# A change to a kernel

A Trainium2 kernel in Tile. Each change is traced through the code before it is run; then its result is given, and at the end why.

## The inputs

From the reference program:

~~~python
kernel_name = 'mk_hybrid_d1_jaxref_r8_484a71'
~~~

The reference program's inputs, by name, type and shape:

~~~text
L0_attn_a_x: float32 [4, 256, 512]
L0_attn_a_w_attn: float32 [1536, 512]
L0_attn_a_w_proj: float32 [512, 512]
L0_attn_a_adapter_wte: float32 [10, 512]
L0_attn_a_gating: float32 [1]
L0_attn_b_in_proj_w: float32 [18560, 512]
L0_attn_b_conv_w: float32 [10240, 1, 4]
L0_attn_b_conv_b: float32 [10240]
L0_attn_b_dt_bias: float32 [128]
L0_attn_b_A_log: float32 [128]
L0_attn_b_D: float32 [128]
L0_attn_b_norm_w: float32 [8192]
L0_attn_b_out_w: float32 [512, 8192]
L0_ffn_weight: float32 [512, 512]
L0_ffn_bias: float32 [512]
L0_ffn_centroids: float32 [64, 512]
L0_ffn_assignments: int32 [512]
~~~

## The kernel

This version passes the check below. Parts that the changes do not touch are left out, as marked.

~~~python
from contextlib import ExitStack
import numpy as np
import concourse.bass as bass
import concourse.tile as tile
# ... lines 5 to 10 stand in the diff
AX = mybir.AxisListType
PSUM = bass.MemoryType.PSUM
DRAM = bass.MemoryType.DRAM
P = 128
B, L, C = 4, 256, 512
NT = B * L
TT = NT // P
KC = C // P
NH, HD = 32, 16
NA = 10
H, PD, N, G = 128, 64, 128, 8
INTER = H * PD
NB = INTER // P
GB = NB // G
NCL = 64
EPS = 1e-5
COLS = {}
_at = 0
for _name, _w in (
    ("ident", 128), ("tri", 384), ("neg", 128), ("fold", 128), ("dup", 128),
    ("rq", 256), ("rk", 256), ("bdk", 4), ("bdv", 128), ("idx", 1),
):
    COLS[_name] = (_at, _at + _w)
    _at += _w
NCOL = _at
NCOL_KEEP = COLS["tri"][1]
def constants():
    c = np.zeros((P, NCOL), np.float32)
    def put(name, v):
# ... lines 40 to 47 stand in the diff
    put("dup", (slot & (r[:, None] % 32 == r[None, :] % 16)).astype(np.float32))
    theta = (
        np.float32(1.0)
        / np.float32(10000.0) ** (np.arange(0, HD, 2, dtype=np.float32) / np.float32(HD))
    ).astype(np.float32)
    angle = np.outer(np.arange(L, dtype=np.float32), theta).astype(np.float32)
    cos, sin = np.cos(angle).T, np.sin(angle).T
    table = np.tile(np.concatenate([cos, cos, -sin, sin], 0), (4, 1)).astype(np.float32)
    put("rq", table * np.float32(0.25))
    put("rk", table)
    put("bdk", (r[:, None] // 32 == np.arange(4)[None, :]).astype(np.float32))
    put("bdv", (np.arange(80)[:, None] // NA == r[None, :] // HD).astype(np.float32))
    put("idx", r[:, None].astype(np.float32))
    return c
@with_exitstack
def hybrid_kernel(
    ctx: ExitStack,
    tc: tile.TileContext,
    x_in, cst, wq, wk, wv, wte, wproj, gating,
    win, wdt, wout, nw, cw, cb, dskip, dtb, alog,
    ffw, ffb, cent, asg, out,
):
# ... lines 70 to 79 stand in the diff
        load(x[:, t, :], xv[:, t, :])
    load(con, cst[:, :NCOL_KEEP])
    ident = con[:, : COLS["ident"][1]]
# ... lines 83 to 97 stand in the diff
            ts = range(half * 4, half * 4 + 4)
            hs = slice(half * 4, half * 4 + 4)
            for t in ts:
                st = ln.tile([P, 6], F32, name="st")
                nc.vector.bn_stats(st, x[:, t, :])
                nc.vector.bn_aggr(mv[:, t, :], st)
            nc.scalar.activation(rstd[:, hs], mv[:, hs, 1], AF.Sqrt, bias=eps)
            nc.vector.reciprocal(rstd[:, hs], rstd[:, hs])
            for t in ts:
                xn = ln.tile([P, C], F32, name="xn")
                nc.vector.tensor_scalar(
                    xn, x[:, t, :], mv[:, t, 0:1], rstd[:, t : t + 1], ALU.subtract, ALU.mult
                )
# ... lines 111 to 117 stand in the diff
            w1 = pool("a_w", 1)
            wk_ = pool("a_qkv", 1)
            p2 = pool("a2", 2)
            p3 = pool("a3", 3)
            ps = pool("a_m", 2, space=PSUM)
            ps_s = pool("a_s", 3, space=PSUM)
            ps_t = pool("a_t", 2, space=PSUM)
            ps_y = pool("a_y", 1, space=PSUM)
            acon = w1.tile([P, NCOL - NCOL_KEEP], F32, name="acon")
            load(acon, cst[:, NCOL_KEEP:])
            col = lambda name: acon[:, COLS[name][0] - NCOL_KEEP : COLS[name][1] - NCOL_KEEP]
            wq_s = w1.tile([P, KC, 2 * C], F32, name="wq_s")
            wk_s = w1.tile([P, KC, 2 * C], F32, name="wk_s")
            wv_s = w1.tile([P, KC, C], F32, name="wv_s")
            wp_s = w1.tile([P, KC, C], F32, name="wp_s")
            wte_s = w1.tile([P, KC, 80], F32, name="wte_s")
            gate_s = w1.tile([P, 1], F32, name="gate_s")
            load(wte_s, wte)
            load(wk_s, wk)
            load(wv_s, wv)
# ... lines 138 to 151 stand in the diff
                    nc.tensor.matmul(
                        pk[:, blk, :], wk_s[:, k, blk * P : (blk + 1) * P], wte_s[:, k, :NA],
                        start=(k == 0), stop=(k == KC - 1),
                    )
            ak = w1.tile([P, 8, NA], F32, name="ak")
            nc.vector.tensor_copy(ak, pk)
            pk2 = ps.tile([P, 8, NA], F32, name="pk2", tag="m")
            nc.tensor.matmul(
                pk2.rearrange("p b a -> p (b a)"), col("dup"), ak.rearrange("p b a -> p (b a)"),
                start=True, stop=True,
            )
            akbd = w1.tile([P, 8, 4, NA], F32, name="akbd")
            nc.vector.tensor_copy(ak, pk2)
            nc.vector.tensor_tensor(
                akbd,
                ak.unsqueeze(2).to_broadcast([P, 8, 4, NA]),
                col("bdk").unsqueeze(1).unsqueeze(3).to_broadcast([P, 8, 4, NA]),
                ALU.mult,
            )
            pv = ps.tile([80, C], F32, name="pv", tag="m")
            for k in range(KC):
                nc.tensor.matmul(
                    pv, wte_s[:, k, :], wv_s[:, k, :], start=(k == 0), stop=(k == KC - 1)
                )
            avbd = w1.tile([80, 4, P], F32, name="avbd")
            nc.vector.tensor_tensor(
                avbd,
                pv.rearrange("p (s c) -> p s c", s=4),
# ... lines 180 to 186 stand in the diff
                toks = slice(hb * 512, hb * 512 + 512)
                qs = wk_.tile([P, 8, 512], F32, name="qs")
                kr = wk_.tile([P, 8, 512], F32, name="kr")
                v = wk_.tile([P, 4, C], F32, name="v")
                for blk in range(8):
                    pq = ps.tile([P, 512], F32, name="pq", tag="m")
                    for k in range(KC):
                        nc.tensor.matmul(
                            pq, wk_s[:, k, blk * P : (blk + 1) * P], xnT[:, k, toks],
                            start=(k == 0), stop=(k == KC - 1),
                        )
                    kc = p2.tile([P, 512], F32, name="kc")
                    nc.vector.tensor_tensor(
                        kc.rearrange("p (b t) -> p b t", b=2),
                        pq.rearrange("p (b t) -> p b t", b=2), rk, ALU.mult,
                    )
                    pq = ps.tile([P, 512], F32, name="pq", tag="m")
                    for k in range(KC):
                        nc.tensor.matmul(
                            pq, wq_s[:, k, blk * P : (blk + 1) * P], xnT[:, k, toks],
                            start=(k == 0), stop=(k == KC - 1),
                        )
                    nc.vector.tensor_tensor(
                        qs[:, blk, :].rearrange("p (b t) -> p b t", b=2),
                        pq.rearrange("p (b t) -> p b t", b=2), rq, ALU.mult,
                    )
                    pf = ps.tile([P, 512], F32, name="pf", tag="m")
                    nc.tensor.matmul(pf, col("fold"), kc, start=True, stop=True)
                    nc.scalar.copy(kr[:, blk, :], pf)
                for tt in range(4):
                    t = hb * 4 + tt
                    pq = ps.tile([P, 512], F32, name="pq", tag="m")
                    for k in range(KC):
                        nc.tensor.matmul(
                            pq, xnT[:, k, t * P : (t + 1) * P], wv_s[:, k, :],
                            start=(k == 0), stop=(k == KC - 1),
                        )
                    nc.scalar.copy(v[:, tt, :], pq)
                state = {}
                def begin(tt):
                    pa = ps.tile([P, NH, NA], F32, name="pa", tag="m")
# ... lines 228 to 234 left out
                    nm = p2.tile([P, NH], F32, name="nm")
                    nc.vector.tensor_reduce(nm, pa, AX.X, ALU.max, negate=True)
                    ea = p2.tile([P, NH, NA], F32, name="ea")
                    nc.vector.tensor_tensor(
                        ea, pa, nm.unsqueeze(2).to_broadcast([P, NH, NA]), ALU.add
                    )
                    nc.scalar.activation(ea, ea, AF.Exp, scale=float(4.0 / np.sqrt(np.float32(C))))
                    sa = p2.tile([P, NH], F32, name="sa")
                    nc.vector.tensor_reduce(sa, ea, AX.X, ALU.add)
                    nc.vector.reciprocal(sa, sa)
                    nc.vector.tensor_scalar(sa, sa, gate_s, None, ALU.mult)
                    nc.vector.tensor_tensor(
                        ea, ea, sa.unsqueeze(2).to_broadcast([P, NH, NA]), ALU.mult
                    )
                    pt = ps.tile([80, 4, P], F32, name="pt", tag="m")
# ... lines 250 to 255 left out
                    rs = p2.tile([P, NH], F32, name="rs")
                    state[tt] = {"paT": paT, "rs": rs}
                def scores(tt, heads):
                    b, it = divmod(tt, 2)
                    n = P * (it + 1)
                    nh = len(heads)
                    sc = ps_s.tile([P, nh, n], F32, name="sc", tag="sc")
                    for u, h in enumerate(heads):
                        blk, s = divmod(h, 4)
                        rows = slice(32 * s, 32 * s + 32)
                        nc.tensor.matmul(
                            sc[:, u, :],
                            qs[rows, blk, tt * P : (tt + 1) * P],
                            kr[rows, blk, b * L : b * L + n],
                            start=True, stop=True,
                        )
                    nc.vector.tensor_tensor(
                        sc[:, :, n - P :], sc[:, :, n - P :],
                        col("neg").unsqueeze(1).to_broadcast([P, nh, P]), ALU.add,
                    )
                    nm = p3.tile([P, nh], F32, name="nmx", tag="nmx")
                    nc.vector.tensor_reduce(nm, sc, AX.X, ALU.max, negate=True)
                    e = p3.tile([P, nh, n], F32, name="e", tag="e")
                    rs = state[tt]["rs"]
                    for u, h in enumerate(heads):
                        nc.scalar.activation(
                            e[:, u, :], sc[:, u, :], AF.Exp, bias=nm[:, u : u + 1],
                            accum_out=rs[:, h : h + 1],
                        )
                    return e
# ... lines 286 to 297 left out
                def weigh(tt, heads, eT, first):
                    b, it = divmod(tt, 2)
                    if first:
                        state[tt]["y"] = ps_y.tile([P, C], F32, name="py", tag="py")
                    py = state[tt]["y"]
                    for u, h in enumerate(heads):
                        for jt in range(it + 1):
                            nc.tensor.matmul(
                                py[:, h * HD : (h + 1) * HD],
# ... lines 307 to 310 left out
                def end(tt):
                    t = hb * 4 + tt
                    st = state.pop(tt)
                    ry = p2.tile([P, NH], F32, name="ry")
                    nc.vector.reciprocal(ry, st["rs"])
                    y = p2.tile([P, C], F32, name="y")
                    nc.vector.tensor_tensor(
                        y.rearrange("p (h d) -> p h d", h=NH),
                        st["y"].rearrange("p (h d) -> p h d", h=NH),
                        ry.unsqueeze(2).to_broadcast([P, NH, HD]), ALU.mult,
                    )
                    pa = ps.tile([P, C], F32, name="pya", tag="m")
# ... lines 323 to 327 left out
                    nc.vector.tensor_tensor(y, y, pa, ALU.add)
                    tr = ps.tile([P, KC, P], F32, name="tr", tag="m")
                    for k in range(KC):
                        nc.tensor.transpose(tr[:, k, :], y[:, k * P : (k + 1) * P], ident)
                    yT = p2.tile([P, KC, P], F32, name="yT")
                    nc.scalar.copy(yT, tr)
                    po = ps.tile([P, C], F32, name="po", tag="m")
                    for k in range(KC):
                        nc.tensor.matmul(
                            po, yT[:, k, :], wp_s[:, k, :], start=(k == 0), stop=(k == KC - 1)
                        )
                    nc.vector.tensor_tensor(x[:, t, :], x[:, t, :], po, ALU.add)
                todo = []
                for tt in range(4):
# ... lines 342 to 345 left out
                    for i, heads in enumerate(sets):
                        todo.append((tt, heads, i == 0, i == len(sets) - 1))
                es_, eTs = {}, {}
                for i in range(len(todo) + 3):
                    if i < len(todo):
                        tt, heads, first, last = todo[i]
                        if first:
                            begin(tt)
                        es_[i] = scores(tt, heads)
                    if 2 <= i < len(todo) + 2:
                        tt, heads, first, last = todo[i - 2]
                        eTs[i - 2] = turn(tt, heads, es_.pop(i - 2))
                    if i >= 3:
                        tt, heads, first, last = todo[i - 3]
                        weigh(tt, heads, eTs.pop(i - 3), first)
                        if last:
                            end(tt)
    def ffn(final):
        with ExitStack() as es:
            pool = lambda name, bufs, **kw: es.enter_context(tc.tile_pool(name=name, bufs=bufs, **kw))
            w1 = pool("f1", 1)
            p2 = pool("f2", 2)
# ... lines 368 to 374 stand in the diff
            cnt = ps_c.tile([NCL, P], F32, name="cnt", tag="cnt")
# ... lines 376 to 390 stand in the diff
                e = p2.tile([P, NCL], F32, name="fe")
                se = p2.tile([P, 1], F32, name="fse")
                nc.scalar.activation(e, pl, AF.Exp, bias=nm, scale=10.0, accum_out=se)
                nc.vector.reciprocal(se, se)
                nc.vector.tensor_scalar(hits[:, t, :], e, se, 0.01, ALU.mult, ALU.is_gt)
                nc.vector.tensor_reduce(qsel[:, t : t + 1], hits[:, t, :], AX.X, ALU.max)
                nc.vector.tensor_tensor(dense[:, t, :], pd, ffb_s, ALU.add)
            for t in range(TT):
                nc.tensor.matmul(
                    cnt, hits[:, t, :], ones, start=(t == 0), stop=(t == TT - 1)
                )
            csel = w1.tile([NCL, P], F32, name="csel")
            nc.vector.tensor_scalar(csel, cnt, 0.5, None, ALU.is_gt)
            pr = ps.tile([P, C], F32, name="pr", tag="m")
            nc.tensor.matmul(pr, csel, onehot, start=True, stop=True)
            rsel = w1.tile([P, C], F32, name="rsel")
            nc.vector.tensor_copy(rsel, pr)
            ov = out.rearrange("(t p) c -> p t c", p=P)
            for t in range(TT):
                nc.vector.scalar_tensor_tensor(
                    dense[:, t, :], dense[:, t, :], qsel[:, t : t + 1], rsel, ALU.mult, ALU.mult
                )
                if final:
                    nc.vector.tensor_tensor(dense[:, t, :], x[:, t, :], dense[:, t, :], ALU.add)
                    load(ov[:, t, :], dense[:, t, :])
                else:
                    nc.gpsimd.tensor_tensor(x[:, t, :], x[:, t, :], dense[:, t, :], ALU.add)
    def mixer():
# ... lines 419 to 446 stand in the diff
            cw_s = w1.tile([P, NB + 2 * G, 4], F32, name="cw_s")
            load(cw_s, cw)
            cb_s = w1.tile([P, NB + 2 * G], F32, name="cb_s")
            load(cb_s, cb)
            nw_s = w1.tile([P, NB], F32, name="nw_s")
# ... lines 452 to 471 stand in the diff
                nc.vector.scalar_tensor_tensor(e, v, -1.0, v, ALU.mult, ALU.min)
                nc.scalar.activation(e, e, AF.Exp)
                lg = dp.tile([P, NT], F32, name="dl")
                nc.scalar.activation(lg, e, AF.Ln, bias=ones[:, 0:1])
                s = dp.tile([P, NT], F32, name="dsr")
                nc.vector.tensor_scalar(s, e, 1.0 / 3.0, -0.5, ALU.mult, ALU.add)
                nc.vector.tensor_tensor(s, s, e, ALU.mult)
                nc.vector.scalar_tensor_tensor(s, s, 1.0, e, ALU.add, ALU.mult)
                nc.vector.tensor_tensor(s, s, lg, ALU.subtract)
                nc.vector.scalar_tensor_tensor(s, e, 0.01, s, ALU.is_lt, ALU.mult)
                nc.vector.tensor_tensor(lg, lg, s, ALU.add)
                dt = dp.tile([P, NT], F32, name="ddt")
                nc.vector.scalar_tensor_tensor(dt, v, 0.0, lg, ALU.max, ALU.add)
                nc.vector.tensor_scalar(dt, dt, 0.0, None, ALU.max)
                da = dp.tile([P, NT], F32, name="dda")
                nc.vector.tensor_scalar(da, dt, a_s, -1.0, ALU.mult, ALU.mult)
                nc.vector.memset(s, 1.0)
                nc.vector.memset(s.rearrange("p (c i) -> p c i", i=P)[:, :, 0:1], 0.0)
                cum = dp.tile([P, NT], F32, name="dcum")
                nc.vector.tensor_tensor_scan(cum, s, da, 0.0, ALU.mult, ALU.add)
                load(cumd, cum)
# ... lines 493 to 513 stand in the diff
                nc.scalar.activation(
                    acc, pp, AF.Identity, bias=cb_s[:, ch : ch + 1], scale=cw_s[:, ch, 3:4]
                )
                av = acc.rearrange("p (b t) -> p b t", b=B)
                pv = pp.rearrange("p (b t) -> p b t", b=B)
                for tap in range(3):
                    d = 3 - tap
                    nc.vector.scalar_tensor_tensor(
# ... lines 522 to 568 stand in the diff
                    hs = slice(half * 4, half * 4 + 4)
                    tr = ps.tile([P, 4, P], F32, name="trx", tag="m")
# ... lines 571 to 670 stand in the diff
    ffn(True)
def arrange(inputs):
    f = {k[3:]: np.asarray(v) for k, v in inputs.items()}
    def turned(w):
        return np.ascontiguousarray(w.T.reshape(-1, P, w.shape[0]).transpose(1, 0, 2))
    wa = f["attn_a_w_attn"]
    r = np.arange(2 * C)
    head, d = r // 32, r % 32
# ... lines 679 to 692 stand in the diff
        "cst": constants(),
        "wq": turned(wa[:C][slots]),
        "wk": turned(wa[C : 2 * C][slots]),
        "wv": turned(wa[2 * C :]),
        "wte": turned(wte),
        "wproj": turned(f["attn_a_w_proj"]),
        "gating": f["attn_a_gating"].reshape(1, 1),
        "win": win,
        "wdt": turned(wi[(2 * NB + 2 * G) * P :]),
        "wout": wo,
        "nw": f["attn_b_norm_w"].reshape(NB, P).T,
        "cw": cw,
        "cb": f["attn_b_conv_b"].reshape(-1, P).T,
        "dskip": np.repeat(f["attn_b_D"], PD).reshape(NB, P).T,
        "dtb": f["attn_b_dt_bias"].reshape(H, 1),
        "alog": f["attn_b_A_log"].reshape(H, 1),
        "ffw": turned(f["ffn_weight"]),
        "ffb": f["ffn_bias"].reshape(1, C),
        "cent": turned(f["ffn_centroids"]),
        "asg": f["ffn_assignments"].reshape(1, C),
    }
    return {k: np.ascontiguousarray(v) for k, v in a.items()}
def kernel(**inputs):
# ... lines 716 to 719 left out
    for name, a in arrange(inputs).items():
        arrays[f"in_{name}_dram"] = a
        args.append(
            nc.dram_tensor(
                f"in_{name}_dram", a.shape, mybir.dt.from_np(a.dtype), kind="ExternalInput"
            ).ap()
        )
    args.append(nc.dram_tensor("out_0_dram", (NT, C), F32, kind="ExternalOutput").ap())
# ... lines 728 to 730 left out
    return r.results[0]["out_0_dram"].reshape(B, L, C)
~~~

## The check

Each version is built for the chip and then run in the instruction-level simulator with its race detector on. The run must end, and the outputs must be finite and agree with the reference within bounds. A version can fail by a data race, a semaphore race, a deadlock, NaN or inf, wrong values, a read of memory that it has not written, or a refusal by the build. The simulator fills memory that was never written with NaN and refuses most reads of bytes that still belong to an earlier tile. Tile gives a tile its slot at its first write; tiles of one tag take their slots in the order in which the code first writes them, while other ready work may be reordered; a deadlock over slots is found when the kernel is built.

## Change 1, to the kernel above

~~~diff
--- before.py
+++ after.py
@@ -5,6 +5,7 @@
 from concourse import mybir
 from concourse._compat import with_exitstack
 F32 = mybir.dt.float32
+F32R = mybir.dt.float32r
 I32 = mybir.dt.int32
 AF = mybir.ActivationFunctionType
 ALU = mybir.AluOpType
@@ -40,8 +41,8 @@
         c[: v.shape[0], COLS[name][0] : COLS[name][1]] = v
     r = np.arange(P)
     put("ident", np.eye(P, dtype=np.float32))
-    upper = (r[None, :] >= r[:, None]).astype(np.float32) * 0.25
-    put("tri", np.concatenate([upper, np.full((P, P), 0.25, np.float32), upper], 1))
+    upper = (r[None, :] >= r[:, None]).astype(np.float32)
+    put("tri", np.concatenate([upper, upper, np.ones((P, P), np.float32)], 1))
     put("neg", np.where(r[None, :] > r[:, None], -1e30, 0.0).astype(np.float32))
     slot = r[:, None] // 32 == r[None, :] // 32
     put("fold", (slot & (r[:, None] % 16 == r[None, :] % 16)).astype(np.float32))
@@ -70,10 +71,8 @@
     nc = tc.nc
     load = nc.sync.dma_start
     keep = ctx.enter_context(tc.tile_pool(name="keep", bufs=1))
-    ln = ctx.enter_context(tc.tile_pool(name="ln", bufs=2))
     dram = ctx.enter_context(tc.tile_pool(name="dram", bufs=1, space=DRAM))
     x = keep.tile([P, TT, C], F32, name="x")
-    xnT = keep.tile([P, KC, NT], F32, name="xnT")
     con = keep.tile([P, NCOL_KEEP], F32, name="con")
     xv = x_in.rearrange("(t p) c -> p t c", p=P)
     for t in range(TT):
@@ -83,15 +82,21 @@
     tri = con[:, COLS["tri"][0] : COLS["tri"][1]]
     eps = keep.tile([P, 1], F32, name="eps")
     nc.vector.memset(eps, EPS)
-    eps4 = keep.tile([P, 1], F32, name="eps4")
-    nc.vector.memset(eps4, 4 * EPS)
     ones = keep.tile([P, P], F32, name="ones")
     nc.vector.memset(ones, 1.0)
-    ffw_s = keep.tile([P, KC, C], F32, name="ffw_s")
-    cent_s = keep.tile([P, KC, NCL], F32, name="cent_s")
-    ffb_s = keep.tile([P, C], F32, name="ffb_s")
-    onehot = keep.tile([NCL, C], F32, name="onehot")
-    def layernorm(ps):
+    def split(hl, v):
+        nc.scalar.copy(hl[0], v)
+        nc.vector.tensor_tensor(hl[1], v, hl[0].bitcast(F32), ALU.subtract)
+    def mm3(o, ls, rs):
+        n = len(ls)
+        for k in range(n):
+            (lh, ll), (rh, rl) = ls[k], rs[k]
+            nc.tensor.matmul(o, lh, rh, start=(k == 0), stop=False)
+            nc.tensor.matmul(o, lh, rl, start=False, stop=False)
+            nc.tensor.matmul(o, ll, rh, start=False, stop=(k == n - 1))
+    def layernorm(ps, xs):
+        es = ExitStack()
+        ln = es.enter_context(tc.tile_pool(name="ln", bufs=2))
         mv = ln.tile([P, TT, 2], F32, name="mv")
         rstd = ln.tile([P, TT], F32, name="rstd")
         for half in range(2):
@@ -111,7 +116,12 @@
                 tr = ps.tile([P, KC, P], F32, name="tr", tag="m")
                 for k in range(KC):
                     nc.tensor.transpose(tr[:, k, :], xn[:, k * P : (k + 1) * P], ident)
-                nc.scalar.copy(xnT[:, :, t * P : (t + 1) * P], tr)
+                ts_ = slice(t * P, (t + 1) * P)
+                if len(xs) == 1:
+                    nc.scalar.copy(xs[0][:, :, ts_], tr)
+                else:
+                    split([v[:, :, ts_] for v in xs], tr)
+        es.close()
     def attention():
         with ExitStack() as es:
             pool = lambda name, bufs, **kw: es.enter_context(tc.tile_pool(name=name, bufs=bufs, **kw))
@@ -138,14 +148,6 @@
             load(wq_s, wq)
             load(gate_s, gating.to_broadcast([P, 1]))
             load(wp_s, wproj)
-            load(cent_s, cent)
-            load(ffw_s, ffw)
-            load(ffb_s, ffb.to_broadcast([P, C]))
-            asg_i = w1.tile([NCL, C], I32, name="asg_i")
-            load(asg_i, asg.to_broadcast([NCL, C]))
-            asg_f = w1.tile([NCL, C], F32, name="asg_f")
-            nc.vector.tensor_copy(asg_f, asg_i)
-            nc.vector.tensor_scalar(onehot, asg_f, col("idx")[:NCL], None, ALU.is_equal)
             pk = ps.tile([P, 8, NA], F32, name="pk", tag="m")
             for blk in range(8):
                 for k in range(KC):
@@ -180,7 +182,8 @@
                 col("bdv")[:80].unsqueeze(1).to_broadcast([80, 4, P]),
                 ALU.mult,
             )
-            layernorm(ps)
+            xnT = w1.tile([P, KC, NT], F32, name="xnT")
+            layernorm(ps, [xnT])
             rq = col("rq").unsqueeze(1).to_broadcast([P, 2, L])
             rk = col("rk").unsqueeze(1).to_broadcast([P, 2, L])
             for hb in range(2):
@@ -368,7 +371,25 @@
             ps = pool("f_m", 3, space=PSUM)
             ps_l = pool("f_l", 2, space=PSUM)
             ps_c = pool("f_c", 1, space=PSUM)
-            layernorm(ps)
+            ffb_s = w1.tile([P, C], F32, name="ffb_s")
+            load(ffb_s, ffb.to_broadcast([P, C]))
+            idx_s = w1.tile([NCL, 1], F32, name="idx_s")
+            load(idx_s, cst[:NCL, COLS["idx"][0] : COLS["idx"][1]])
+            asg_i = w1.tile([NCL, C], I32, name="asg_i")
+            load(asg_i, asg.to_broadcast([NCL, C]))
+            onehot = w1.tile([NCL, C], F32, name="onehot")
+            nc.vector.tensor_copy(onehot, asg_i)
+            nc.vector.tensor_scalar(onehot, onehot, idx_s, None, ALU.is_equal)
+            xs = [w1.tile([P, KC, NT], F32R, name=f"fx{i}") for i in range(2)]
+            raw = w1.tile([P, KC, C], F32, name="ffw_r")
+            load(raw, ffw)
+            fw = [w1.tile([P, KC, C], F32R, name=f"ffw{i}") for i in range(2)]
+            split(fw, raw)
+            rawc = w1.tile([P, KC, NCL], F32, name="cent_r")
+            load(rawc, cent)
+            ce = [w1.tile([P, KC, NCL], F32R, name=f"cent{i}") for i in range(2)]
+            split(ce, rawc)
+            layernorm(ps, xs)
             hits = w1.tile([P, TT, NCL], F32, name="hits")
             qsel = w1.tile([P, TT], F32, name="qsel")
             dense = w1.tile([P, TT, C], F32, name="dense")
@@ -376,15 +397,11 @@
             for t in range(TT):
                 rows = slice(t * P, (t + 1) * P)
                 pl = ps_l.tile([P, NCL], F32, name="pl", tag="pl")
-                for k in range(KC):
-                    nc.tensor.matmul(
-                        pl, xnT[:, k, rows], cent_s[:, k, :], start=(k == 0), stop=(k == KC - 1)
-                    )
+                mm3(pl, [[v[:, k, rows] for v in xs] for k in range(KC)],
+                    [[v[:, k, :] for v in ce] for k in range(KC)])
                 pd = ps.tile([P, C], F32, name="pd", tag="m")
-                for k in range(KC):
-                    nc.tensor.matmul(
-                        pd, xnT[:, k, rows], ffw_s[:, k, :], start=(k == 0), stop=(k == KC - 1)
-                    )
+                mm3(pd, [[v[:, k, rows] for v in xs] for k in range(KC)],
+                    [[v[:, k, :] for v in fw] for k in range(KC)])
                 nm = p2.tile([P, 1], F32, name="fnm")
                 nc.vector.tensor_reduce(nm, pl, AX.X, ALU.max, negate=True)
                 nc.vector.tensor_scalar(nm, nm, 10.0, None, ALU.mult)
@@ -419,28 +436,29 @@
         with ExitStack() as es:
             pool = lambda name, bufs, **kw: es.enter_context(tc.tile_pool(name=name, bufs=bufs, **kw))
             w1 = pool("m1", 1)
-            pw = pool("mw", 4)
+            pw = pool("mw", 3)
             ps = pool("m_m", 2, space=PSUM)
             ps_p = pool("m_p", 2, space=PSUM)
             ps_y = pool("m_y", 1, space=PSUM)
-            NPIECE, PB = win.shape[0], win.shape[2]
-            pieces = {}
-            def weights(i):
-                for n in range(i // PB, min(i // PB + 4, NPIECE)):
-                    if n not in pieces:
-                        w = pw.tile([P, PB, KC, P], F32, name="w", tag="w")
-                        load(w, win[n])
-                        pieces[n] = w
-                return pieces[i // PB][:, i % PB]
+            NW = win.shape[0]
+            raws, pieces = {}, {}
+            xs = [w1.tile([P, KC, NT], F32R, name=f"mx{i}") for i in range(2)]
+            def fetch(i):
+                if i < NW and i not in raws:
+                    raws[i] = pw.tile([P, KC, P], F32, name="wr", tag="wr", bufs=3)
+                    load(raws[i], win[i])
+            def prepare(i):
+                for n in range(i, i + 3):
+                    fetch(n)
+                if i < NW and i not in pieces:
+                    pieces[i] = [pw.tile([P, KC, P], F32R, name=f"w{j}", tag=f"w{j}") for j in range(2)]
+                    split(pieces[i], raws.pop(i))
             def project(w):
                 pp = ps_p.tile([P, NT], F32, name="pp", tag="pp")
                 for half in range(2):
                     cols = slice(half * 512, half * 512 + 512)
-                    for k in range(KC):
-                        nc.tensor.matmul(
-                            pp[:, cols], w[:, k, :], xnT[:, k, cols],
-                            start=(k == 0), stop=(k == KC - 1),
-                        )
+                    mm3(pp[:, cols], [[v[:, k, :] for v in w] for k in range(KC)],
+                        [[v[:, k, cols] for v in xs] for k in range(KC)])
                 return pp
             wdt_s = w1.tile([P, KC, P], F32, name="wdt_s")
             load(wdt_s, wdt)
@@ -452,20 +470,19 @@
             load(nw_s, nw)
             dh = w1.tile([P, NB], F32, name="dh")
             load(dh, dskip)
-            nc.vector.tensor_scalar(dh, dh, 0.5, None, ALU.mult)
             dtb_s = w1.tile([P, 1], F32, name="dtb_s")
             load(dtb_s, dtb)
             a_s = w1.tile([P, 1], F32, name="a_s")
             load(a_s, alog)
             nc.scalar.activation(a_s, a_s, AF.Exp)
-            weights(0)
-            layernorm(ps)
+            layernorm(ps, xs)
             cumd = dram.tile([H, NT], F32, name="cumd")
-            cum_t = w1.tile([P, TT, H], F32, name="cum_t")
+            col_t = w1.tile([P, H, B, 3], F32, name="col_t")
             dt_t = w1.tile([P, TT, H], F32, name="dt_t")
-            suf_t = w1.tile([P, B, H], F32, name="suf_t")
             with tc.tile_pool(name="dt", bufs=1) as dp:
-                pp = project(wdt_s)
+                wd = [dp.tile([P, KC, P], F32R, name=f"wd{i}") for i in range(2)]
+                split(wd, wdt_s)
+                pp = project(wd)
                 v = dp.tile([P, NT], F32, name="dv")
                 nc.scalar.activation(v, pp, AF.Identity, bias=dtb_s)
                 e = dp.tile([P, NT], F32, name="de")
@@ -493,21 +510,25 @@
                 suf = dp.tile([P, B, P], F32, name="dsuf")
                 first = cum.rearrange("p (b c i) -> p b c i", b=B, c=2)[:, :, 0, :]
                 nc.vector.tensor_tensor(
-                    suf, first[:, :, P - 1 : P].to_broadcast([P, B, P]), first, ALU.subtract
+                    suf, first, first[:, :, P - 1 : P].to_broadcast([P, B, P]), ALU.subtract
                 )
                 for half in range(2):
-                    for src, dst, scale in ((cum, cum_t, 1.0), (dt, dt_t, 0.5)):
+                    for src, d in ((cum, 0), (dt, 1)):
                         tr = ps.tile([P, 4, P], F32, name="trd", tag="m")
                         for q in range(4):
                             c = half * 4 + q
                             nc.tensor.transpose(tr[:, q, :], src[:, c * P : (c + 1) * P], ident)
-                        nc.scalar.activation(
-                            dst[:, half * 4 : half * 4 + 4, :], tr, AF.Copy, scale=scale
-                        )
+                        if d:
+                            nc.scalar.copy(dt_t[:, half * 4 : half * 4 + 4, :], tr)
+                        else:
+                            nc.scalar.copy(
+                                col_t[:, :, 2 * half : 2 * half + 2, 0:2].rearrange("p h b c -> p b c h"),
+                                tr.rearrange("p (b c) h -> p b c h", b=2),
+                            )
                 tr = ps.tile([P, 4, P], F32, name="trd", tag="m")
                 for b in range(B):
                     nc.tensor.transpose(tr[:, b, :], suf[:, b, :], ident)
-                nc.scalar.copy(suf_t, tr)
+                nc.scalar.copy(col_t[:, :, :, 2].rearrange("p h b -> p b h"), tr)
             p2 = pool("m2", 2)
             def conv(pp, ch, tag, bufs):
                 acc = p2.tile([P, NT], F32, name="acc", tag=tag, bufs=bufs)
@@ -522,47 +543,40 @@
                         av[:, :, d:], pv[:, :, : L - d], cw_s[:, ch, tap : tap + 1], av[:, :, d:],
                         ALU.mult, ALU.add,
                     )
-                th = p2.tile([P, NT], F32, name="th", tag="th")
-                nc.scalar.activation(th, acc, AF.Tanh, scale=0.5)
-                nc.vector.scalar_tensor_tensor(acc, th, 1.0, acc, ALU.add, ALU.mult)
+                nc.scalar.activation(acc, acc, AF.Silu)
                 return acc
-            def group_scores(g):
-                bt = conv(project(weights(18 * g)), NB + g, "gb", GB + 1)
-                ct = conv(project(weights(18 * g + 1)), NB + G + g, "gb", GB + 1)
-                gm = p2.tile([P, B, 3 * P], F32, name="gm", tag="gm")
+            def scores(bt, ct):
+                gm = p2.tile([P, B, 3, P], F32, name="gm", tag="gm")
                 for b in range(B):
-                    pg = ps.tile([P, 3 * P], F32, name="pg", tag="m")
-                    nc.tensor.matmul(
-                        pg[:, : 2 * P], bt[:, b * L : b * L + P], ct[:, b * L : (b + 1) * L],
-                        start=True, stop=True,
-                    )
-                    nc.tensor.matmul(
-                        pg[:, 2 * P :], bt[:, b * L + P : (b + 1) * L], ct[:, b * L + P : (b + 1) * L],
-                        start=True, stop=True,
-                    )
-                    nc.vector.tensor_tensor(gm[:, b, :], pg, tri, ALU.mult)
+                    pg = ps.tile([P, 3, P], F32, name="pg", tag="m")
+                    k0, k1 = bt[:, b * L : b * L + P], bt[:, b * L + P : (b + 1) * L]
+                    q0, q1 = ct[:, b * L : b * L + P], ct[:, b * L + P : (b + 1) * L]
+                    nc.tensor.matmul(pg[:, 0, :], k0, q0, start=True, stop=True)
+                    nc.tensor.matmul(pg[:, 2, :], k0, q1, start=True, stop=True)
+                    nc.tensor.matmul(pg[:, 1, :], k1, q1, start=True, stop=True)
+                    nc.vector.tensor_tensor(gm[:, b], pg, tri.rearrange("p (s i) -> p s i", s=3), ALU.mult)
                 return gm
             def rows(h):
-                r = p2.tile([P, NT], F32, name="r", tag="r", bufs=3)
+                r = p2.tile([P, NT], F32, name="r", tag="r", bufs=2)
                 load(r, cumd[h : h + 1, :].to_broadcast([P, NT]))
                 return r
-            def decayed(h, r, gm):
+            def differences(h, r):
                 e = p2.tile([P, B, 3, P], F32, name="em", tag="em")
+                rv = r.rearrange("p (b c i) -> p b c i", b=B, c=2)
                 for b in range(B):
-                    r0, r1 = r[:, b * L : b * L + P], r[:, b * L + P : (b + 1) * L]
-                    nc.vector.tensor_scalar(
-                        e[:, b, 0, :], r0, cum_t[:, 2 * b, h : h + 1], 0.0, ALU.subtract, ALU.min
-                    )
-                    nc.vector.tensor_scalar(
-                        e[:, b, 1, :], r1, suf_t[:, b, h : h + 1], 0.0, ALU.add, ALU.min
-                    )
-                    nc.vector.tensor_scalar(
-                        e[:, b, 2, :], r1, cum_t[:, 2 * b + 1, h : h + 1], 0.0, ALU.subtract, ALU.min
-                    )
-                ef = e.rearrange("p b s i -> p (b s i)")
-                nc.scalar.activation(ef, ef, AF.Exp)
-                nc.vector.tensor_tensor(ef, ef, gm.rearrange("p b i -> p (b i)"), ALU.mult)
+                    for c in range(2):
+                        nc.vector.tensor_scalar(
+                            e[:, b, c, :], rv[:, b, c, :], col_t[:, h, b, c : c + 1], 0.0,
+                            ALU.subtract, ALU.min,
+                        )
+                nc.vector.tensor_tensor(
+                    e[:, :, 2, :], rv[:, :, 1, :],
+                    col_t[:, h, :, 2:3].to_broadcast([P, B, P]), ALU.subtract,
+                )
+                nc.scalar.activation(e, e, AF.Exp)
                 return e
+            def weighted(e, gm):
+                nc.vector.tensor_tensor(e, e, gm, ALU.mult)
             def turned(n, x2):
                 xd = p2.tile([P, TT, P], F32, name="xd", tag="xd", bufs=1)
                 for half in range(2):
@@ -571,100 +585,141 @@
                     for q in range(4):
                         c = half * 4 + q
                         nc.tensor.transpose(tr[:, q, :], x2[:, c * P : (c + 1) * P], ident)
-                    nc.vector.tensor_tensor(
-                        xd[:, hs, :].rearrange("p c (h d) -> p c h d", h=2),
-                        tr.rearrange("p c (h d) -> p c h d", h=2),
-                        dt_t[:, hs, 2 * n : 2 * n + 2].unsqueeze(3).to_broadcast([P, 4, 2, PD]),
-                        ALU.mult,
-                    )
+                    nc.scalar.copy(xd[:, hs, :], tr)
+                xv = xd.rearrange("p c (h d) -> p c h d", h=2)
+                nc.gpsimd.tensor_tensor(
+                    xv, xv, dt_t[:, :, 2 * n : 2 * n + 2].unsqueeze(3).to_broadcast([P, TT, 2, PD]),
+                    ALU.mult,
+                )
                 return xd
-            def mixed(n, x2, gt, xd, es2, sq):
+            def product(xd, es2):
                 py = ps_y.tile([P, B, L], F32, name="pyy", tag="pyy")
                 for b in range(B):
                     for hh in range(2):
                         o = py[hh * PD : (hh + 1) * PD, b, :]
                         d = slice(hh * PD, (hh + 1) * PD)
-                        ev = es2[hh][:, b].rearrange("p s i -> p (s i)")
-                        nc.tensor.matmul(o, xd[:, 2 * b, d], ev[:, : 2 * P], start=True, stop=False)
-                        nc.tensor.matmul(
-                            o[:, P:], xd[:, 2 * b + 1, d], ev[:, 2 * P :], start=False, stop=True
-                        )
-                gb = p2.tile([P, NT], F32, name="gb", tag="gb", bufs=GB + 1)
+                        ev = es2[hh]
+                        nc.tensor.matmul(o[:, :P], xd[:, 2 * b, d], ev[:, b, 0, :], start=True, stop=True)
+                        nc.tensor.matmul(o[:, P:], xd[:, 2 * b, d], ev[:, b, 2, :], start=True, stop=False)
+                        nc.tensor.matmul(o[:, P:], xd[:, 2 * b + 1, d], ev[:, b, 1, :], start=False, stop=True)
+                return py
+            def gated(n, x2, gt, py, sq):
+                gb = p2.tile([P, NT], F32, name="gb", tag="gb", bufs=3)
                 nc.vector.scalar_tensor_tensor(
                     gb, x2, dh[:, n : n + 1], py.rearrange("p b t -> p (b t)"), ALU.mult, ALU.add
                 )
                 nc.vector.tensor_tensor(gb, gb, gt, ALU.mult)
+                load(spill[(n // GB) % 2][n % GB], gb)
                 if sq is None:
                     sq = p2.tile([P, NT], F32, name="sq", tag="sq")
                     nc.scalar.activation(sq, gb, AF.Square)
                 else:
-                    s1 = p2.tile([P, NT], F32, name="s1", tag="th")
+                    s1 = p2.tile([P, NT], F32, name="s1", tag="s1", bufs=1)
                     nc.scalar.activation(s1, gb, AF.Square)
                     nc.gpsimd.tensor_tensor(sq, sq, s1, ALU.add)
-                return gb, sq
-            def out_weights(g):
-                ws = []
-                for half in range(2):
-                    w = p2.tile([P, 4, C], F32, name="wo", tag="wo")
-                    load(w, wout[2 * g + half])
-                    n0 = g * GB + half * 4
-                    nc.gpsimd.tensor_tensor(
-                        w, w, nw_s[:, n0 : n0 + 4].unsqueeze(2).to_broadcast([P, 4, C]), ALU.mult
-                    )
-                    ws.append(w)
-                return ws
-            def finish(gbs, sq, ws):
+                return sq
+            spill = [dram.tile([GB, P, NT], F32, name=f"spill{i}") for i in range(2)]
+            def out_weights(g, k):
+                r = pw.tile([P, C], F32, name="wor", tag="wor", bufs=2)
+                load(r, wout[g * GB + k])
+                n = g * GB + k
+                w = [pw.tile([P, C], F32R, name=f"wo{j}", tag=f"wo{j}", bufs=GB) for j in range(2)]
+                nc.scalar.activation(w[0], r, AF.Copy, scale=nw_s[:, n : n + 1])
+                nc.vector.scalar_tensor_tensor(
+                    w[1], r, nw_s[:, n : n + 1], w[0].bitcast(F32), ALU.mult, ALU.subtract
+                )
+                return w
+            def root(sq):
                 pq = ps.tile([P, TT], F32, name="pqs", tag="m")
                 for t in range(TT):
                     nc.tensor.matmul(
                         pq[:, t : t + 1], sq[:, t * P : (t + 1) * P], ones[:, 0:1], start=True, stop=True
                     )
                 rg = p2.tile([P, TT], F32, name="rg", tag="rg")
-                nc.scalar.activation(rg, pq, AF.Sqrt, bias=eps4, scale=1.0 / (GB * P))
+                nc.scalar.activation(rg, pq, AF.Sqrt, bias=eps, scale=1.0 / (GB * P))
                 nc.vector.reciprocal(rg, rg)
-                for t in range(TT):
-                    po = ps.tile([P, C], F32, name="pog", tag="m")
-                    for k in range(GB):
-                        nc.tensor.matmul(
-                            po, gbs[k][:, t * P : (t + 1) * P], ws[k // 4][:, k % 4, :],
-                            start=(k == 0), stop=(k == GB - 1),
-                        )
-                    nc.vector.scalar_tensor_tensor(
-                        x[:, t, :], po, rg[:, t : t + 1], x[:, t, :], ALU.mult, ALU.add
-                    )
-            gms, stage, gbs, sqs, wos = {}, {}, {}, {}, {}
-            gms[0] = group_scores(0)
+                return rg
+            def recall(g, t):
+                hl = []
+                for half in range(2):
+                    r = p2.tile([P, 4, P], F32, name="gr", tag="gr", bufs=2)
+                    load(r, spill[g % 2][half * 4 : half * 4 + 4, :, t * P : (t + 1) * P].rearrange("k p t -> p k t"))
+                    s = [p2.tile([P, 4, P], F32R, name=f"gh{j}", tag=f"gh{j}", bufs=3) for j in range(2)]
+                    split(s, r)
+                    hl.append(s)
+                return hl
+            def finish(t, hl, ws, rg):
+                po = ps.tile([P, C], F32, name="pog", tag="m")
+                mm3(po, [[v[:, k % 4, :] for v in hl[k // 4]] for k in range(GB)],
+                    [[v for v in ws[k]] for k in range(GB)])
+                nc.vector.scalar_tensor_tensor(
+                    x[:, t, :], po, rg[:, t : t + 1], x[:, t, :], ALU.mult, ALU.add
+                )
+            order = [("b", 0), ("c", 0)]
+            for n in range(NB):
+                order += [("x", n), ("g", n)]
+                if n % GB == 6 and n // GB + 1 < G:
+                    order.append(("b", n // GB + 1))
+                if n % GB == 7 and n // GB + 1 < G:
+                    order.append(("c", n // GB + 1))
+            at = {v: i for i, v in enumerate(order)}
+            def projected(kind, n):
+                i = at[kind, n]
+                prepare(i + 1)
+                prepare(i + 2)
+                return project(pieces.pop(i))
+            prepare(0)
+            prepare(1)
+            bt = conv(projected("b", 0), NB, "gb", 3)
+            ct = conv(projected("c", 0), NB + G, "gb", 3)
+            gms = {0: scores(bt, ct)}
             rr = {h: rows(h) for h in range(2)}
-            for n in range(NB + 2):
-                g = n // GB
-                if n < NB:
-                    gi = n % GB
-                    if gi == 6:
-                        wos[g] = out_weights(g)
-                    i = 18 * g + 2 + 2 * gi
-                    x2 = conv(project(weights(i)), n, "x2", 2)
-                    pp = project(weights(i + 1))
-                    gt = p2.tile([P, NT], F32, name="gt", tag="gt")
-                    nc.scalar.activation(gt, pp, AF.Tanh, scale=0.5)
-                    nc.vector.scalar_tensor_tensor(gt, gt, 1.0, pp, ALU.add, ALU.mult)
-                if 1 <= n <= NB:
-                    m = n - 1
+            stage, sqs, wos, rgs, todo = {}, {}, {}, {}, []
+            recalled = []
+            PER = {1: 2, 2: 2, 3: 2, 4: 1, 5: 1}
+            for i in range(NB + 8):
+                g, gi = divmod(i, GB)
+                if i < NB:
+                    x2 = conv(projected("x", i), i, "x2", 2)
+                if 1 <= i <= NB:
+                    m = i - 1
+                    px2, gt, xd, em = stage.pop(m)
+                    py = product(xd, em)
                     sq = sqs.get(m // GB)
-                    gb, sqs[m // GB] = mixed(m, *stage.pop(m), sq)
-                    gbs.setdefault(m // GB, []).append(gb)
-                if n < NB:
-                    if gi == GB - 1 and g + 1 < G:
-                        gms[g + 1] = group_scores(g + 1)
-                    xd = turned(n, x2)
+                    sqs[m // GB] = gated(m, px2, gt, py, sq)
+                if i < NB:
+                    pp = projected("g", i)
+                    gt = p2.tile([P, NT], F32, name="gt", tag="gt", bufs=1)
+                    nc.scalar.activation(gt, pp, AF.Silu)
                     em = []
-                    for h in (2 * n, 2 * n + 1):
-                        em.append(decayed(h, rr.pop(h), gms[g]))
+                    for h in (2 * i, 2 * i + 1):
+                        em.append(differences(h, rr.pop(h)))
                         if h + 2 < H:
                             rr[h + 2] = rows(h + 2)
-                    stage[n] = (x2, gt, xd, em)
-                if n >= GB + 1 and (n - 1) % GB == 0:
-                    q = (n - 1) // GB - 1
-                    finish(gbs.pop(q), sqs.pop(q), wos.pop(q))
+                if gi == 0 and i >= GB:
+                    rgs[g - 1] = root(sqs.pop(g - 1))
+                    todo = [(g - 1, t) for t in range(TT)]
+                for _ in range(PER.get(gi, 0)):
+                    if recalled:
+                        q, t, hl = recalled.pop(0)
+                        finish(t, hl, wos[q], rgs[q])
+                if i < NB:
+                    xd = turned(i, x2)
+                    if gi == 6 and g + 1 < G:
+                        bt = conv(projected("b", g + 1), NB + g + 1, "gb", 3)
+                    if gi == 7 and g + 1 < G:
+                        ct = conv(projected("c", g + 1), NB + G + g + 1, "gb", 3)
+                        gms[g + 1] = scores(bt, ct)
+                    for e in em:
+                        weighted(e, gms[g])
+                    stage[i] = (x2, gt, xd, em)
+                for _ in range(PER.get(gi + 1, 0)):
+                    if todo:
+                        q, t = todo.pop(0)
+                        recalled.append((q, t, recall(q, t)))
+                if gi >= 5 and g < G:
+                    ks = {5: (0, 1, 2), 6: (3, 4, 5), 7: (6, 7)}[gi]
+                    wos.setdefault(g, []).extend(out_weights(g, k) for k in ks)
     attention()
     ffn(False)
     mixer()
@@ -679,14 +734,17 @@
     slots = head * HD + np.where(d < HD, d, (d - HD + HD // 2) % HD)
     wte = np.tile(f["attn_a_adapter_wte"], (8, 1))
     wi = f["attn_b_in_proj_w"]
-    order = []
-    for g in range(G):
-        order += [2 * NB + g, 2 * NB + G + g]
-        for n in range(g * GB, (g + 1) * GB):
-            order += [NB + n, n]
+    order = [2 * NB, 2 * NB + G]
+    for n in range(NB):
+        order += [NB + n, n]
+        g, gi = divmod(n, GB)
+        if g + 1 < G and gi == 6:
+            order.append(2 * NB + g + 1)
+        if g + 1 < G and gi == 7:
+            order.append(2 * NB + G + g + 1)
     blocks = wi[: (2 * NB + 2 * G) * P].reshape(-1, P, KC, P)[order]
-    win = np.ascontiguousarray(blocks.reshape(-1, 2, P, KC, P).transpose(0, 4, 1, 3, 2))
-    wo = f["attn_b_out_w"].T.reshape(NB // 4, 4, P, C).transpose(0, 2, 1, 3)
+    win = np.ascontiguousarray(blocks.transpose(0, 3, 2, 1))
+    wo = f["attn_b_out_w"].T.reshape(NB, P, C)
     cw = f["attn_b_conv_w"].reshape(-1, P, 4).transpose(1, 0, 2)
     a = {
         "x": f["attn_a_x"].reshape(NT, C),
~~~

### Trace

1. Hunks, in the diff's order.
   - `F32R` is added. `tri` becomes upper, upper, ones with no 0.25.
   - Pool `ln` and tiles `xnT`, `eps4`, `ffw_s`, `cent_s`, `ffb_s`, `onehot` leave the top level.
   - `split`, `mm3` and `layernorm(ps, xs)` with a local `ln` pool are new.
   - Attention loses the ffn loads and gains its own `xnT`.
   - ffn loads its own weights, splits them and uses `mm3`.
   - Mixer: one-block weight fetches (`wr`, `w0`, `w1`), split `xs`, `col_t` in place of `cum_t`/`suf_t`, Silu, and `[P,B,3,P]` score tiles.
   - Mixer, second half: DRAM `spill`, `recall` (`gr`, `gh0`, `gh1`), `finish` per token tile, and a new main loop.
   - Host: new `order`, `win`, `wo`.

2. `split`: `nc.scalar.copy(hl[0], v)` writes the high part and VectorE writes `v - hl[0].bitcast(F32)`. When `v` is `tr`, only one VectorE input is PSUM, which the Trainium skill's PSUM page permits. Both parts are SBUF F32R tiles, and no DMA writes an F32R tile, so there is no casting DMA on the sync queue. In `mm3` both operands are F32R and the output is fp32 PSUM. `start` falls only on the first matmul of k=0 and `stop` on the last of k=n-1. The only dropped product is low times low. Values hold.

3. ffn: who writes `onehot`? `tensor_copy(onehot, asg_i)` follows the load, then `is_equal` against `idx_s`, loaded from the `idx` column for 64 rows. `raw`, `rawc` and `ffb_s` are each loaded before use. `xs` is filled by `layernorm` for all eight t before `mm3`. Its w1 tiles are near 86 KiB, so space is no question there.

4. Attention: `xnT` is allocated before `layernorm(ps, [xnT])`, and the one-element branch copies `tr`. Its keep tiles shrink. The `ln` pool closes before later tiles of outer pools appear; Tile addresses are symbolic until scheduling, and the passing code also adds tiles to `w1` after later pools open. Closed.

5. Decay arithmetic. `cum` restarts per 128-token chunk, since `s` is 0 at each chunk start. `suf` is now first_j minus last, so `r1 - col_t[...,2]` equals r1 + last - first_j, as before. It is a sum of non-positive terms, so losing `min` cannot overflow Exp. Slots 0 and 1 keep `min 0`, and `tri` masks them. `scores` puts k0·q0 in 0, k1·q1 in 1, k0·q1 in 2, matching upper, upper, ones. `product` uses 0 and 2 with chunk 2b, and 1 with 2b+1. The slots agree.

6. `col_t` writes: for half=1, c = 4..7 gives b = 2,3, matching `2*half : 2*half+2`. The views are p b c h on both sides, three free dims. All three last-dim entries are written before `differences`.

7. Scale factors: Silu replaces (1+tanh)·v = 2·silu. So 0.25 in `tri`, 0.5 in `dt_t`, 0.5 in `dh` and 4·EPS must all vanish together. All four do. The gate has no halving left over either.

8. `product` in PSUM: `py` spans two banks, b=0,1 in the first. The `start=True` for `o[:, :P]` closes at once. Then `o[:, P:]` opens and its accumulating matmul follows with no other start between. The bit clear of a later b hits finished sums only; data stays. Head halves are different quadrants. Mixer banks: 2 + 4 + 2 = 8.

9. Weight ring. `prepare(0)` loads 0,1,2 and splits 0. `prepare(1)` loads 3 and splits 1. `projected("b",0)` calls `prepare(1)` again: 1 has been popped from `raws`, so `fetch(1)` loads it a second time, into a tile nobody reads. Does that starve `wr` with three slots? Unsplit are 2 and 3, and the repeat takes the third. Load 4 can take that tile's slot after its release, which depends only on its accessors, here one DMA. Then 2 is split. The next trip repeats with 2. This is waste, not a cycle, and the stale entry is never used because `pieces` already holds that index.

10. `w0`/`w1` with three slots: 0, 1, 2 are live during `project` of 0, and 3 is split only after. At the end, indices at or beyond `NW` = 144 are skipped. The host list is b, c, then x, g per n, with b after gi 6 and c after gi 7. The device calls x, g, then b or c in the same iteration. The orders match, and `transpose(0, 3, 2, 1)` gives [p, k, o].

11. `gb` tag, 3 slots: at i=6 `bt` is made, at i=7 `gated(6)` takes one, then `ct` takes the third; `bt` and `ct` are released after `scores`. `em`, 2 slots: `product(i-1)` precedes `differences` of i. `x2` has 2 slots with two live. `gt` and `xd` have one slot each and are last read in `gated`/`product` before rewriting. `r`: one is popped before the next is loaded.

12. `gh0`/`gh1`, 3 slots: at gi=0 two recalls need four tiles each, while `finish` of the first comes in the next iteration. Is this a deadlock? The fourth first write waits for `finish(0)`, which needs only tiles 1 and 2, `wos`, `rgs` and a `pog` slot. Tag `m` tiles between (none on the recalled data) do not need the fourth tile. Other ready work may pass the blocked copy, so `finish(0)` frees two slots. No cycle.

13. Counts: recalls at gi 0..4 are 2,2,2,1,1 = 8, and finishes at gi 1..5 are the same. `wo` has 8 slots; new ones start at gi=5 after the last finish of the prior group. The last i is 71, so group 7 is finished at i=65..69. `spill[g % 2]` is rewritten two groups later, after all recalls, and Tile tracks the DRAM tile, so each read waits for its DMA.

14. Mixer space in bytes.
   - keep: 16384+2048+32+512 = 18976.
   - m1: 32768+2048+1280+320+256+256+64+6144+4096 = 47232.
   - mw: 6144+12288+4096+32768 = 55296.
   - m2: gb 12288, x2 8192, gm 12288, r 8192, em 12288, xd 4096, gt 4096, sq 8192, s1 4096, rg 64, gr 4096, gh 12288 = 90176.
   - Sum: 211680, against about 208 KiB. It fits by about 1,200 bytes, with `ln` and `dt` closed. Small builder constants could eat some of this.

15. New operand forms: `AF.Copy` with a `[128,1]` scale. The ScalarE page says scale may be a per-partition pointer. `Silu` is in its function list. The GpSimd multiply in `turned` touches SBUF only, after ScalarE copied `tr` out of PSUM.

16. Weighing: no certain fault was found. The residual risks are the margin of about 1,200 bytes and the builder's handling of F32R operands. The riskiest new access is the fourth `gh` tile, closed by `finish(t, hl, wos[q], rgs[q])` needing only the first two. The forecast is a pass.

Verdict before the run: it passes the check (chance of passing: 71 in 100).

### Result

The version passed the check.

## Why change 1 passed

A near version produced NaN or inf:

~~~text
NonfiniteError: dt.float32@em_3932_set:[[1536, 128], [1, 1536]]_acted has 10085 nonfinite elements, 5.129496256510416%
~~~

From that version to this one:

~~~diff
--- before.py
+++ after.py
@@ -564,16 +564,18 @@
                 e = p2.tile([P, B, 3, P], F32, name="em", tag="em")
                 rv = r.rearrange("p (b c i) -> p b c i", b=B, c=2)
-                for o, i, cl in (
-                    (e[:, :, 0:2, :], rv, col_t[:, h, :, 0:2]),
-                    (e[:, :, 2:3, :], rv[:, :, 1:2, :], col_t[:, h, :, 2:3]),
-                ):
-                    n = cl.shape[-1]
-                    nc.vector.tensor_tensor(
-                        o, i, cl.unsqueeze(3).to_broadcast([P, B, n, P]), ALU.subtract
-                    )
+                for b in range(B):
+                    for c in range(2):
+                        nc.vector.tensor_scalar(
+                            e[:, b, c, :], rv[:, b, c, :], col_t[:, h, b, c : c + 1], 0.0,
+                            ALU.subtract, ALU.min,
+                        )
+                nc.vector.tensor_tensor(
+                    e[:, :, 2, :], rv[:, :, 1, :],
+                    col_t[:, h, :, 2:3].to_broadcast([P, B, P]), ALU.subtract,
+                )
                 nc.scalar.activation(e, e, AF.Exp)
                 return e
             def weighted(e, gm):
-                nc.vector.scalar_tensor_tensor(e, e, 1.0, gm, ALU.min, ALU.mult)
+                nc.vector.tensor_tensor(e, e, gm, ALU.mult)
             def turned(n, x2):
                 xd = p2.tile([P, TT, P], F32, name="xd", tag="xd", bufs=1)
~~~

The delicate place is `nc.scalar.activation(e, e, AF.Exp)` in `differences`. `da` is never positive, so `cum` only falls within a 128-token chunk. In slots 0 and 1, an entry with query earlier than key is therefore a positive difference, in some entries large enough here for Exp to overflow. `tri` zeroes these entries only afterwards, in `weighted`.

The line that keeps it right is `ALU.subtract, ALU.min` with 0.0, which caps both slots before Exp. Slot 2 needs no cap. It subtracts `first` minus its last value, so it is `r1 + last - first_j`, two non-positive terms, and the `tensor_tensor` there cannot overflow.

The near version subtracted without a cap, ran Exp, and clamped later with `ALU.min` against 1.0. The message names an `em` tile of 128 by 1536, which is `[P, B, 3, P]`, as `acted`: 10085 of 196608 elements, 5.13%. Of the instructions that write `em`, the subtractions give finite values and the late `min` gives at most 1.0 times a finite `gm`, so it was the activation that wrote those infinities. The late `min` would make infinities 1.0 before `gm`, but the check rejects nonfinite values on the way. What the near version returns on a chip was not run.

The kernel before the change was protected by `0.0, ALU.subtract, ALU.min` in `decayed`, and by `ALU.add, ALU.min` for the middle slot. The rule comes from the check and the message.

The trace in hindsight. The forecast was right. Step 5 decided it: it found that slots 0 and 1 keep `min 0` and that slot 2 is a sum of non-positive terms. It did not spell out that `tri` alone would come too late, because the check rejects an infinity before the mask.

Recounted: the space sum 211680 bytes, margin about 1,200, the 8 PSUM banks, 144 weight blocks, and 8 recalls and 8 finishes per group.

The pass settles, for build and simulator, the tight margin, the F32R operands, the repeated `wr` loads of step 9 and the fourth `gh` tile of step 12. Step 4 leaned partly on precedent in the passing code.

To carry over. When a masked exponential is rewritten, check that each argument, including entries masked later, is capped or provably non-positive before Exp: a clamp or mask after it leaves an infinity that this check reports.
